# A change to a kernel

A Trainium2 kernel in Tile for eight cores. Each change is traced through the code before it is run; then its result is given, and at the end why.

## The inputs

From the reference program:

~~~python
kernel_name = 'mk_adj_resnorm_d2_adj_r2_5b0937'
~~~

The reference program's inputs, by name, type and shape, before any split over the cores:

~~~text
x: bfloat16 [16, 512, 128]
adj: bfloat16 [512, 512]
L0_gnn_W1: bfloat16 [256, 128]
L0_gnn_b1: bfloat16 [256]
L0_gnn_g1: bfloat16 [256]
L0_gnn_be1: bfloat16 [256]
L0_gnn_W2: bfloat16 [128, 256]
L0_gnn_b2: bfloat16 [128]
L0_gnn_g2: bfloat16 [128]
L0_gnn_be2: bfloat16 [128]
L1_gnn_alpha_train: bfloat16 [512]
L1_gnn_w: bfloat16 [128, 128]
L1_gnn_d: bfloat16 [128]
L1_gnn_fc_in_w: bfloat16 [128, 128]
L1_gnn_fc_in_b: bfloat16 [128]
~~~

## The kernel

This version passes the check below.

~~~python
import concourse.bass as bass
import concourse.tile as tile
from concourse import mybir
from concourse.kernels.custom_comms.operand import DstId, get_peer_info, remote_transfer
from concourse.libnrt import ArmIdentity
from math import comb
BF = mybir.dt.bfloat16
F32 = mybir.dt.float32
ALU = mybir.AluOpType
ACT = mybir.ActivationFunctionType
AX = mybir.AxisListType
EPS = 1e-5
DT = 0.125
SH = 0.125
GROUPS = [list(range(8))]
BY_LOGICAL = {ArmIdentity(k, n=128).logical: ArmIdentity(k, n=128).pa for k in range(128)}
def input_shard_spec():
    return {"x": (("core_a", "core_b", "hbm"), None, None)}
def kernel(tc, ins, outs):
    nc = tc.nc
    out = outs[0]
    V, S, P, T = nc.vector, nc.scalar, nc.gpsimd, nc.tensor
    with tc.sbuf_pool(name="c", bufs=1) as sb, tc.psum_pool(name="pm", bufs=8) as pm:
        def st(shape, dt, name):
            return sb.tile(shape, dt, name=name)
        def bank(nm, dt=F32):
            return pm.tile([128, 512 if dt == F32 else 1024], dt, name=nm, tag="bank")
        wn = st([128, 128], BF, "wn")
        vec = st([8, 128], BF, "vec")
        al = st([128, 4], BF, "al")
        A = st([128, 4, 512], BF, "A")
        X = st([128, 2, 512], BF, "X")
        w1n = st([128, 2, 128], BF, "w1n")
        w2n = st([128, 256], BF, "w2n")
        fcw = st([128, 128], BF, "fcw")
        ident = st([128, 128], BF, "ident")
        ident2 = st([128, 128], BF, "ident2")
        dI = st([128, 128], BF, "dI")
        ones = st([128, 128], BF, "ones")
        mones = st([128, 1], BF, "mones")
        Cb = st([128, 128], BF, "Cb")
        ex1 = st([128, 2, 3], F32, "ex1")
        ex2 = st([128, 3], F32, "ex2")
        ev1 = st([128, 8, 6], F32, "ev1")
        ev2 = st([128, 8, 3], F32, "ev2")
        GX2 = st([128, 8, 4, 64], BF, "GX2")
        GX3 = st([128, 8, 4, 64], BF, "GX3")
        G3 = st([128, 4, 512], BF, "G3")
        GM = st([128, 8, 9, 16], BF, "GM")
        every = [st([128, 8, 512], BF, f"every{b}") for b in range(2)]
        pid = nc.tensor.partition_id()
        pidp = nc.gpsimd.partition_id()
        PQ = st([128, 272], BF, "PQ")
        coefs = sorted({comb(k, j) for k in range(8) for j in range(k + 1)})
        sid = {c: st([128, 128], BF, f"sid{c}") for c in coefs + [9]}
        fcs = {c: st([128, 128], BF, f"fcs{c}") for c in sorted({comb(8, j) for j in range(9)})}
        with tc.collective(replica_groups=GROUPS, shared_outs=[ev1[:], ev2[:], GX2[:], GX3[:], GM[:], every[0][:], every[1][:]], sems=11) as cc, \
                tc.manual_schedule():
            S.preload_act_table_set("natural_log_exp_and_others")
            adj = ins["adj"].rearrange("(p k) m -> p k m", k=4)
            nc.sync.dma_start(A[:, 0:2, :], adj[:, 0:2, :])
            nc.scalar.dma_start(A[:, 2:4, :], adj[:, 2:4, :])
            nc.sync.dma_start(X[:], ins["x"].rearrange("b (p k) d -> p b (k d)", k=4))
            nc.sync.dma_start(w1n[:], ins["L0_gnn_W1"].rearrange("(c p) d -> p c d", c=2))
            nc.sync.dma_start(al[:], ins["L1_gnn_alpha_train"].rearrange("(p k) -> p k", k=4))
            nc.sync.dma_start(wn[:], ins["L1_gnn_w"][:, :])
            nc.sync.dma_start(vec[4:5, :], ins["L1_gnn_d"][:].unsqueeze(0))
            nc.sync.dma_start(vec[0:2, :], ins["L0_gnn_g1"].rearrange("(c p) -> c p", c=2))
            nc.sync.dma_start(vec[2:4, :], ins["L0_gnn_be1"].rearrange("(c p) -> c p", c=2))
            nc.sync.dma_start(vec[5:6, :], ins["L1_gnn_fc_in_b"][:].unsqueeze(0))
            nc.sync.dma_start(vec[6:7, :], ins["L0_gnn_g2"][:].unsqueeze(0))
            nc.sync.dma_start(vec[7:8, :], ins["L0_gnn_be2"][:].unsqueeze(0))
            V.memset(ones[:], 1.0)
            V.memset(mones[:], -1.0)
            V.memset(ex1[:], 1.0)
            V.memset(ex2[:], 1.0)
            eps = st([128, 1], F32, "eps")
            V.memset(eps[:], EPS)
            shb = st([128, 1], F32, "shb")
            V.memset(shb[:], SH)
            P.affine_select(out=ident[:], in_=ones[:], compare_op=ALU.is_equal, fill=0.0, base=0,
                            pattern=[[-1, 128]], channel_multiplier=1)
            nc.gpsimd.dma_start(fcw[:], ins["L1_gnn_fc_in_w"][:, :])
            nc.gpsimd.dma_start(w2n[:], ins["L0_gnn_W2"][:, :])
            pid16 = pidp * 16
            wide = ones[:].unsqueeze(1).to_broadcast([128, 4, 128])
            def warm(n, nm, half=False):
                wb = bank(nm)
                for _ in range(n):
                    T.matmul(wb[:], lhsT=ones[:], rhs=wide, start=True, stop=True)
                if half:
                    T.matmul(wb[:, 0:256], lhsT=ones[:], rhs=wide[:, 0:2, :], start=True, stop=True)
            warm(5, "w0", True)
            A4 = A[:].rearrange("p k (q j) -> p k j q", j=4)
            rs = st([128, 4], F32, "rs")
            junkA = st([128, 512], BF, "junkA")
            Ad = st([128, 4, 128], BF, "Ad")
            dps = bank("dps")
            ats = [bank(f"at{j}", BF) for j in range(4)]
            V.tensor_scalar(Cb[:], ident[:], 1.0 / 128, None, ALU.subtract)
            P.tensor_copy(PQ[:, 0:16], Cb[:, bass.ds(pid16, 16)])
            V.tensor_scalar(dI[:], ident[:], -1.0, None, ALU.mult)
            V.tensor_scalar(ident2[:], ident[:], 2.0, None, ALU.mult)
            sl = list(sid)
            for c in sl[:10]:
                V.tensor_scalar(sid[c][:], Cb[:], DT * c, None, ALU.mult)
            for k in range(4):
                P.affine_select(out=Ad[:, k, :], in_=A4[:, k, k, :], compare_op=ALU.is_equal, fill=0.0, base=0,
                                pattern=[[-1, 128]], channel_multiplier=1)
                if k % 2 == 0:
                    S.activation(junkA[:], A[:, k, :], ACT.Copy, accum_out=rs[:, k:k + 1])
                else:
                    V.tensor_reduce(rs[:, k:k + 1], A[:, k, :], AX.X, ALU.add)
            first = [True]
            def colsum(k):
                for j in range(4):
                    T.matmul(dps[:, j:j + 1], lhsT=A4[:, k, j, :], rhs=ones[:, 0:1], start=first[0], stop=False,
                             skip_group_check=True)
                    first[0] = False
            def tposeA(j, k):
                T.transpose(ats[j][:, k * 128:(k + 1) * 128], A4[:, k, j, :], ident[:])
            for k in range(2):
                colsum(k)
                for j in range(4):
                    tposeA(j, k)
            for k in range(2, 4):
                colsum(k)
            for j in range(4):
                T.matmul(dps[:, j:j + 1], lhsT=Ad[:, j, :], rhs=mones[:], start=False, stop=True, skip_group_check=True)
            for j in range(4):
                for k in range(2, 4):
                    tposeA(j, k)
            deg = st([128, 4], F32, "deg")
            dinv = st([128, 4], F32, "dinv")
            V.scalar_tensor_tensor(deg[:], dps[:, 0:4], 1.0, rs[:, 0:4], ALU.add, ALU.add)
            S.activation(deg[:], deg[:], ACT.Ln)
            ab = st([128, 4], F32, "ab")
            S.activation(dinv[:], deg[:], ACT.Exp, scale=-0.5)
            AT = st([128, 4, 512], BF, "AT")
            Xs = st([128, 2, 4, 128], BF, "Xs")
            Xv = X[:].rearrange("p b (k d) -> p b k d", k=4)
            dR = st([128, 4, 128], BF, "dR")
            def xs(E, b, k):
                E.tensor_scalar(Xs[:, b, k, :], Xv[:, b, k, :], dinv[:, k:k + 1], None, ALU.mult)
            def unself(k):
                P.tensor_tensor(A4[:, k, k, :], A4[:, k, k, :], ident[:], ALU.subtract)
            V.tensor_copy(AT[:, 0, :], ats[0][:, 0:512])
            for k in range(2):
                unself(k)
            for k in range(2):
                S.activation(dR[:, k, :], ident[:], ACT.Copy, scale=dinv[:, k:k + 1])
            for k in range(2, 4):
                V.tensor_scalar(dR[:, k, :], ident[:], dinv[:, k:k + 1], None, ALU.mult)
            for k in range(3):
                xs(V, 0, k)
            xs(P, 0, 3)
            S.copy(AT[:, 1, :], ats[1][:, 0:512])
            S.activation(ab[:], al[:], ACT.Exp, scale=-1.0)
            for j in range(2, 4):
                V.tensor_copy(AT[:, j, :], ats[j][:, 0:512])
            for k in range(2):
                xs(P, 1, k)
            xs(V, 1, 2)
            V.tensor_scalar(ab[:], ab[:], 1.0, 2.0 / DT, ALU.add, ALU.mult)
            xs(V, 1, 3)
            V.reciprocal(ab[:], ab[:])
            G = st([128, 4, 512], BF, "G")
            G4 = G[:].rearrange("p k (q j) -> p k j q", j=4)
            for k in range(2, 4):
                unself(k)
            drow = st([128, 512], F32, "drow")
            aggT = st([128, 2, 512], BF, "aggT")
            wT = st([128, 128], BF, "wT")
            w1T = st([128, 256], BF, "w1T")
            tp = bank("tp", BF)
            T.transpose(tp[:, 256:384], w1n[:, 0, :], ident[:])
            T.transpose(tp[:, 384:512], w1n[:, 1, :], ident[:])
            T.transpose(tp[:, 0:128], wn[:], ident[:])
            agg = [bank("agg0")]
            def agg_id(b, js=range(4)):
                for j in js:
                    T.matmul(agg[b][:, j * 128:(j + 1) * 128], lhsT=Xs[:, b, j, :], rhs=ident[:],
                             start=(j == 0), stop=False, skip_group_check=True)
            def agg_mm(b, j):
                T.matmul(agg[b][:], lhsT=Xs[:, b, j, :], rhs=AT[:, j, :], start=False, stop=(j == 3), skip_group_check=True)
            drp = bank("drp")
            agg_id(0, (0,))
            agg_mm(0, 0)
            T.matmul(drp[:], lhsT=ones[:], rhs=dR[:].rearrange("p k q -> p (k q)"), start=True, stop=True)
            agg_id(0, range(1, 4))
            for j in range(1, 4):
                agg_mm(0, j)
            S.copy(drow[:], drp[:])
            S.copy(w1T[:], tp[:, 256:512])
            for k in range(2):
                S.activation(G[:, k, :], A[:, k, :], ACT.Copy, scale=ab[:, k:k + 1])
            P.tensor_scalar(G[:, 2, :], A[:, 2, :], ab[:, 2:3], None, ALU.mult)
            asum = st([128, 2], F32, "asum")
            ahl = st([128, 2], BF, "ahl")
            def scale_agg(b):
                V.tensor_tensor_reduce(aggT[:, b, :], agg[b][:], drow[:], 1.0, 0.0, ALU.mult, ALU.add, asum[:, b:b + 1])
            fm = st([128, 1], F32, "fm")
            fb = st([128, 1], F32, "fb")
            scale_agg(0)
            V.tensor_scalar(G[:, 3, :], A[:, 3, :], ab[:, 3:4], None, ALU.mult)
            V.tensor_reduce(fm[:], fcw[:], AX.X, ALU.add)
            agg.append(bank("agg1"))
            agg_id(1)
            for j in range(4):
                agg_mm(1, j)
            h1 = {}
            bs = st([128, 2, 2, 6], F32, "bs")
            def do_w1(b):
                for c in (b, 1 - b):
                    h1[c, b] = bank(f"h1{c}{b}")
                    T.matmul(h1[c, b][:], lhsT=w1T[:, c * 128:(c + 1) * 128], rhs=aggT[:, b, :], start=True, stop=True)
            do_w1(0)
            tv = bank("tv", BF)
            T.transpose(tv[:, 0:8], vec[:], ident[0:8, 0:8])
            T.transpose(tv[:, 512:640], w2n[:, 0:128], ident[:])
            T.transpose(tv[:, 640:768], w2n[:, 128:256], ident[:])
            scale_agg(1)
            vc = st([128, 8], F32, "vc")
            ssq = st([128, 2], F32, "ssq")
            junk1 = st([128, 512], BF, "junk1")
            m2 = st([128, 1], F32, "m2")
            S.activation(junk1[:], h1[0, 0][:], ACT.Square, scale=1.0 / 32, accum_out=ssq[:, 0:1])
            S.copy(vc[:], tv[:, 0:8])
            S.copy(wT[:], tp[:, 0:128])
            dc = st([128, 1], F32, "dc")
            wTd = st([128, 128], BF, "wTd")
            do_w1(1)
            V.bn_stats(bs[:, 1, 0, :], h1[1, 0][:])
            P.tensor_tensor(asum[:, 0:1], asum[:, 0:1], asum[:, 1:2], ALU.add)
            P.tensor_copy(ahl[:, 0:1], asum[:, 0:1])
            P.tensor_tensor(ahl[:, 1:2], asum[:, 0:1], ahl[:, 0:1], ALU.subtract)
            P.tensor_scalar(dc[:], vc[:, 4:5], 0.0, 1.0, ALU.max, ALU.min)
            P.tensor_scalar(wTd[:], wT[:], dc[:], None, ALU.mult)
            smp = bank("smp")
            T.matmul(smp[:, 0:1], lhsT=w1T[:, 0:128], rhs=ahl[:, 0:1], start=True, stop=False)
            T.matmul(smp[:, 0:1], lhsT=w1T[:, 0:128], rhs=ahl[:, 1:2], start=False, stop=True)
            S.activation(junk1[:], h1[0, 1][:], ACT.Square, scale=1.0 / 32, accum_out=ssq[:, 1:2])
            S.activation(ex1[:, 0, 1:2], smp[:, 0:1], ACT.Copy, scale=1.0 / 1024)
            S.activation(m2[:], smp[:, 0:1], ACT.Square, scale=1.0 / 1024)
            xtp = bank("xtp", BF)
            for b in range(2):
                for k in range(4):
                    T.transpose(xtp[:, b * 512 + k * 128:b * 512 + (k + 1) * 128], Xv[:, b, k, :], ident[:])
            V.bn_stats(bs[:, 1, 1, :], h1[1, 1][:])
            V.bn_aggr(ex1[:, 1, 1:3], bs[:, 1].rearrange("p b s -> p (b s)"))
            V.scalar_tensor_tensor(ex1[:, 0, 2:3], ssq[:, 0:1], ssq[:, 1:2], m2[:], ALU.add, ALU.subtract)
            inc1 = cc.remote_dma_broadcast_einops(ev1[:], ex1[:].rearrange("p c s -> p (c s)"),
                                                  remote_sem=cc.sems[0], repeat="R p f -> S p R f")
            cc.wait_inc(cc.sems[0], inc1, acquire=[ev1[:]])
            hs = st([128, 2, 2, 512], BF, "hs")
            for c in range(2):
                S.activation(hs[:, c, c, :], h1[c, c][:], ACT.Copy, scale=vc[:, c:c + 1])
            V.tensor_scalar(hs[:, 1, 0, :], h1[1, 0][:], vc[:, 1:2], None, ALU.mult)
            GT = st([128, 4, 512], BF, "GT")
            gs = st([128, 2, 4, 64], BF, "gs")
            gts = [bank(f"gt{h}", BF) for h in range(2)]
            def tposeG(h):
                for jj in range(2):
                    for k in range(4):
                        o = jj * 512 + k * 128
                        T.transpose(gts[h][:, o:o + 128], G4[:, k, h * 2 + jj, :], ident[:])
            def evac_GT(h):
                (V.tensor_copy if h else S.copy)(GT[:, 2 * h:2 * h + 2, :].rearrange("p j n -> p (j n)"), gts[h][:])
            tposeG(0)
            tposeG(1)
            wp = bank("wp")
            T.matmul(wp[:, 0:128], lhsT=wT[:], rhs=wTd[:], start=True, stop=False)
            T.matmul(wp[:, 0:128], lhsT=ident[:], rhs=dI[:], start=False, stop=True)
            D = st([128, 128], BF, "D")
            S.activation(D[:], wp[:, 0:128], ACT.Copy, scale=DT)
            warm(2, "w3")
            D2 = st([128, 128], BF, "D2")
            D4 = PQ[:, 64:192]
            def Pk(k):
                o = 16 * k if k < 4 else 128 + 16 * k
                return PQ[:, o:o + 16]
            P.tensor_scalar(fb[:], vc[:, 5:6], 1.0 / SH, None, ALU.mult)
            P.tensor_tensor(fm[:], fb[:], fm[:], ALU.subtract)
            P.tensor_scalar(fm[:], fm[:], 1.0 / 128, None, ALU.mult)
            for c in fcs:
                P.tensor_scalar(fcs[c][:], fcw[:], fm[:], float(c), ALU.add, ALU.mult)
            for c in sl[10:]:
                P.tensor_scalar(sid[c][:], Cb[:], DT * c, None, ALU.mult)
            def gpow(i):
                gp = bank(f"gp{i}")
                for j in range(4):
                    for k in range(4):
                        rhs = GT[:, k, bass.ds(pid * 64, 64)] if i == 0 else gs[:, 0, k, :]
                        T.matmul(gp[:, j * 64:(j + 1) * 64], lhsT=G4[:, k, j, :], rhs=rhs, start=(k == 0), stop=(k == 3))
                return gp
            p1 = wp
            T.matmul(p1[:, 144:160], lhsT=ident[:], rhs=Pk(0), start=True, stop=False, skip_group_check=True)
            T.matmul(p1[:, 144:160], lhsT=D[:], rhs=Pk(0), start=False, stop=True, skip_group_check=True)
            T.matmul(p1[:, 160:288], lhsT=ident2[:], rhs=D[:], start=False, stop=False, skip_group_check=True)
            T.matmul(p1[:, 160:288], lhsT=D[:], rhs=D[:], start=False, stop=True, skip_group_check=True)
            warm(2, "w4")
            mv1 = st([128, 2, 2], F32, "mv1")
            sd1 = st([128, 2], F32, "sd1")
            rs1 = st([128, 2], F32, "rs1")
            mg1 = st([128, 2], F32, "mg1")
            u1 = st([128, 2], F32, "u1")
            for c in range(2):
                V.bn_aggr(mv1[:, c, :], ev1[:, :, 3 * c:3 * c + 3])
            S.activation(rs1[:], mv1[:, :, 1], ACT.Ln, bias=eps[:])
            V.tensor_tensor(mg1[:], mv1[:, :, 0], vc[:, 0:2], ALU.mult)
            evac_GT(1)
            S.activation(sd1[:], rs1[:], ACT.Exp, scale=0.5)
            S.activation(rs1[:], rs1[:], ACT.Exp, scale=-0.5)
            S.copy(Pk(1), p1[:, 144:160])
            for c in range(2):
                V.scalar_tensor_tensor(u1[:, c:c + 1], sd1[:, c:c + 1], vc[:, 2 + c:3 + c], mg1[:, c:c + 1], ALU.mult, ALU.subtract)
            hT = st([128, 2, 2, 512], BF, "hT")
            w2s = st([128, 256], BF, "w2s")
            o2 = {}
            bs2 = st([128, 2, 6], F32, "bs2")
            def relu(c, b):
                if (c, b) == (0, 1):
                    S.activation(hT[:, c, b, :], h1[c, b][:], ACT.Relu, bias=u1[:, c:c + 1], scale=vc[:, c:c + 1])
                else:
                    V.tensor_scalar(hT[:, c, b, :], hs[:, c, b, :], u1[:, c:c + 1], 0.0, ALU.add, ALU.max)
            def do_w2(b):
                o2[b] = bank(f"o2{b}")
                for c in (b, 1 - b):
                    T.matmul(o2[b][:], lhsT=w2s[:, c * 128:(c + 1) * 128], rhs=hT[:, c, b, :], start=(c == b), stop=(c != b))
            for c in range(2):
                S.activation(w2s[:, c * 128:(c + 1) * 128], tv[:, 512 + c * 128:640 + c * 128], ACT.Copy, scale=rs1[:, c:c + 1])
            relu(0, 0)
            relu(1, 0)
            relu(1, 1)
            relu(0, 1)
            xT = st([128, 2, 512], BF, "xT")
            V.tensor_scalar(xT[:, 0, :], xtp[:, 0:512], vc[:, 7:8], None, ALU.add)
            do_w2(0)
            do_w2(1)
            S.copy(D2[:], p1[:, 160:288])
            p2 = bank("p2")
            T.matmul(p2[:, 0:32], lhsT=ident[:], rhs=PQ[:, 0:32], start=True, stop=False, skip_group_check=True)
            T.matmul(p2[:, 0:32], lhsT=D2[:], rhs=PQ[:, 0:32], start=False, stop=True, skip_group_check=True)
            T.matmul(p2[:, 32:160], lhsT=ident2[:], rhs=D2[:], start=False, stop=False, skip_group_check=True)
            T.matmul(p2[:, 32:160], lhsT=D2[:], rhs=D2[:], start=False, stop=True, skip_group_check=True)
            evac_GT(0)
            S.copy(PQ[:, 32:192], p2[:, 0:160])
            S.activation(xT[:, 1, :], xtp[:, 512:1024], ACT.Identity, bias=vc[:, 7:8])
            gp0 = gpow(0)
            p3 = bank("p3")
            T.matmul(p3[:, 0:64], lhsT=ident[:], rhs=PQ[:, 0:64], start=True, stop=False)
            T.matmul(p3[:, 0:64], lhsT=D4, rhs=PQ[:, 0:64], start=False, stop=True)
            S.copy(PQ[:, 192:256], p3[:, 0:64])
            z = {}
            for b in range(2):
                for h in range(2):
                    z[b, h] = bank(f"z{b}{h}")
            def zx(b):
                for k in range(4):
                    T.matmul(z[b, k // 2][:, (k % 2) * 128:(k % 2 + 1) * 128], lhsT=xT[:, b, k * 128:(k + 1) * 128], rhs=Cb[:],
                             start=(k % 2 == 0), stop=False, skip_group_check=True)
            zx(0)
            zx(1)
            mp = bank("mp")
            def do_M(js):
                for j in js:
                    o = mp[:, j * 16:(j + 1) * 16]
                    for q in range(0, 8 - j):
                        cq = comb(q + j, j)
                        if j == 0 and q == 0:
                            cq = 9
                        T.matmul(o, lhsT=sid[cq][:], rhs=Pk(q), start=False, stop=False, skip_group_check=True)
                    T.matmul(o, lhsT=fcs[comb(8, j)][:], rhs=Pk(8 - j), start=(j == 8), stop=True, skip_group_check=True)
            do_M(range(8, 2, -1))
            V.bn_stats(bs2[:, 0, :], o2[0][:])
            V.bn_stats(bs2[:, 1, :], o2[1][:])
            V.bn_aggr(ex2[:, 1:3], bs2[:].rearrange("p b s -> p (b s)"))
            inc2 = cc.remote_dma_broadcast_einops(ev2[:], ex2[:], remote_sem=cc.sems[1], repeat="R p f -> S p R f")
            cc.wait_inc(cc.sems[1], inc2, acquire=[ev2[:]])
            os2 = st([128, 512], BF, "os2")
            V.tensor_scalar(os2[:], o2[0][:], vc[:, 6:7], None, ALU.mult)
            def Mf(j):
                return GM[:, :, j, :]
            p4 = bank("p4")
            T.matmul(p4[:, 0:16], lhsT=ident[:], rhs=Pk(4), start=True, stop=False)
            T.matmul(p4[:, 0:16], lhsT=D4, rhs=Pk(4), start=False, stop=True)
            mv2 = st([128, 2], F32, "mv2")
            s2 = st([128, 1], F32, "s2")
            mg2 = st([128, 1], F32, "mg2")
            V.bn_aggr(mv2[:], ev2[:])
            V.tensor_tensor(mg2[:], mv2[:, 0:1], vc[:, 6:7], ALU.mult)
            S.activation(s2[:], mv2[:, 1:2], ACT.Ln, bias=eps[:])
            S.activation(s2[:], s2[:], ACT.Exp, scale=-0.5)
            S.copy(gs[:, 0, :, :].rearrange("p j c -> p (j c)"), gp0[:, 0:256])
            incg2 = cc.remote_dma_broadcast_einops(GX2[:].rearrange("p r j c -> p r (j c)"), gs[:, 0].rearrange("p j c -> p (j c)"),
                                                   remote_sem=cc.sems[2], repeat="R p f -> S p R f")
            cc.wait_inc(cc.sems[2], incg2, acquire=[GX2[:]])
            S.copy(Pk(8), p4[:, 0:16])
            oT = st([128, 2, 512], BF, "oT")
            sg2 = st([128, 1], F32, "sg2")
            t2 = st([128, 1], F32, "t2")
            V.tensor_scalar(oT[:, 0, :], os2[:], mg2[:], s2[:], ALU.subtract, ALU.mult)
            V.tensor_tensor(sg2[:], s2[:], vc[:, 6:7], ALU.mult)
            V.tensor_tensor(t2[:], s2[:], mg2[:], ALU.mult)
            def late_oT():
                V.tensor_scalar(oT[:, 1, :], o2[1][:], sg2[:], t2[:], ALU.mult, ALU.subtract)
            def do_z(b):
                for k in range(4):
                    T.matmul(z[b, k // 2][:, (k % 2) * 128:(k % 2 + 1) * 128], lhsT=oT[:, b, k * 128:(k + 1) * 128], rhs=Cb[:],
                             start=False, stop=True, skip_group_check=True)
            def ln_stats(zd, za, ss, b6, ja):
                nd, na = len(zd), len(za)
                for g in range(max(nd, na)):
                    if g < nd:
                        V.bn_stats(b6[:, g, :], zd[g])
                    if g < na:
                        S.activation(ja[:], za[g], ACT.Square, scale=128 ** -0.5, accum_out=ss[:, nd + g, 1:2])
                for g in range(nd):
                    V.bn_aggr(ss[:, g, :], b6[:, g, :])
            def layernorm(zd, za, dst, shift, nm, between=None):
                nd, na = len(zd), len(za)
                ss = st([128, nd + na, 2], F32, f"ss{nm}")
                b6 = st([128, nd, 6], F32, f"b6{nm}")
                ja = st([128, 128], BF, f"ja{nm}")
                ln_stats(zd, za, ss, b6, ja)
                S.activation(ss[:, :, 1], ss[:, :, 1], ACT.Ln, bias=eps[:])
                S.activation(ss[:, :, 1], ss[:, :, 1], ACT.Exp, scale=-0.5)
                if between:
                    between()
                for g in range(max(nd, na)):
                    if g < nd:
                        V.tensor_scalar(dst(g), zd[g], ss[:, g, 1:2], shift, ALU.mult, ALU.add)
                    if g < na:
                        S.activation(dst(nd + g), za[g], ACT.Copy, bias=shift, scale=ss[:, nd + g, 1:2])
            def blk(t, i):
                return t[:, i * 128:(i + 1) * 128]
            y = st([128, 2, 4, 128], BF, "y")
            do_z(0)
            gp1 = gpow(1)
            do_M(range(2, -1, -1))
            between = [late_oT, None]
            for b in range(2):
                if b == 1:
                    do_z(1)
                layernorm([blk(z[b, 0], 0), blk(z[b, 0], 1)], [blk(z[b, 1], 0), blk(z[b, 1], 1)],
                          lambda g: y[:, b, g, :], SH, f"a{b}", between[b])
                if b == 0:
                    S.copy(gs[:, 1, :, :].rearrange("p j c -> p (j c)"), gp1[:, 0:256])
                    incg3 = cc.remote_dma_broadcast_einops(GX3[:].rearrange("p r j c -> p r (j c)"), gs[:, 1].rearrange("p j c -> p (j c)"),
                                                           remote_sem=cc.sems[3], repeat="R p f -> S p R f")
                    cc.wait_inc(cc.sems[3], incg3, acquire=[GX3[:]])
                    Ms = st([128, 144], BF, "Ms")
                    S.copy(Ms[:], mp[:, 0:144])
                    incm = cc.remote_dma_broadcast_einops(GM[:].rearrange("p r j e -> p r (j e)"), Ms[:],
                                                          remote_sem=cc.sems[10], repeat="R p f -> S p R f")
                    cc.wait_inc(cc.sems[10], incm, acquire=[GM[:]])
            U = st([128, 3, 2, 512], BF, "U")
            def do_u(i, b):
                up = bank(f"u{i}{b}")
                for j in range(4):
                    rhs = GT[:, j, :] if i == 1 else GX2[:, :, j, :]
                    T.matmul(up[:], lhsT=y[:, b, j, :], rhs=rhs, start=(j == 0), stop=(j == 3))
                if i == 1:
                    V.tensor_copy(U[:, i, b, :], up[:])
                else:
                    S.copy(U[:, i, b, :], up[:])
            def do_yT(b):
                yp = bank(f"yp{b}", BF)
                for k in range(4):
                    T.transpose(yp[:, k * 128:(k + 1) * 128], y[:, b, k, :], ident[:])
                V.tensor_copy(U[:, 0, b, :], yp[:, 0:512])
            Zp = {}
            Zs = {}
            def reg(stage, b, k):
                if (stage, b) == (0, 1):
                    return blk(Zp[stage, b, k], 0)
                return blk(Zp[stage, b, k // 2], k % 2)
            def do_m(stage, b, ks=range(4), ii=range(3)):
                own = (stage, b) == (0, 1)
                for k in ks:
                    if ii[0] == 0 and (own or k % 2 == 0):
                        Zp[stage, b, k if own else k // 2] = bank(f"Z{stage}{b}{k}")
                for i in ii:
                    for k in ks:
                        T.matmul(reg(stage, b, k), lhsT=U[:, i, b, k * 128:(k + 1) * 128], rhs=Mf(3 * stage + i),
                                 start=((own or k % 2 == 0) and i == 0), stop=(stage == 2 and i == 2), skip_group_check=True)
            def do_app(stage, b, ks=range(4)):
                for k in ks:
                    for j in range(4):
                        T.matmul(reg(stage, b, k), lhsT=G3[:, j, k * 128:(k + 1) * 128], rhs=Zs[stage + 1, b][:, j, :], start=False, stop=(j == 3),
                                 skip_group_check=True)
            def evac(stage, b):
                zs = Zs[stage, b] = st([128, 4, 128], BF, f"Zs{stage}{b}")
                V.tensor_copy(zs[:, 0:2, :].rearrange("p k e -> p (k e)"), Zp[stage, b, 0][:, 0:256])
                S.copy(zs[:, 2:4, :].rearrange("p k e -> p (k e)"), Zp[stage, b, 1][:, 0:256])
            o_sb = [st([128, 4, 128], BF, f"o_sb{b}") for b in range(2)]
            ov = out.rearrange("(r b) (p k) d -> p r b (k d)", b=2, k=4)
            def gather(b, pieces):
                flat = o_sb[b][:].rearrange("p k d -> p (k d)")
                parts = [(1, 4), (4, 8)]
                for arm in tc.SwitchCoreId([mybir.EngineType.Pool, mybir.EngineType.SP], n=128):
                    r = arm.logical % 8
                    pa0 = BY_LOGICAL[arm.logical - r]
                    for lo, hi, *sems in pieces:
                        for (q0, q1), sem in zip(parts, sems):
                            if q0 <= r < q1:
                                cc.remote_dma_fused([remote_transfer(
                                    dst_ids=[DstId(rid=pa0.rid, pnc=pa0.pnc)], dma_engine_mask=get_peer_info(arm.pa, pa0).peer_dma_mask,
                                    remote_sem=cc.sems[sem].sem, src=flat[:, lo:hi], dst=every[b][:, r, lo:hi])])
                    if r == 0:
                        for lo, hi, *sems in pieces:
                            for (q0, q1), sem in zip(parts, sems):
                                total = sum(bin(get_peer_info(BY_LOGICAL[arm.logical + q], pa0).peer_dma_mask).count("1") for q in range(q0, q1))
                                cc.wait_inc(cc.sems[sem], total, acquire=[every[b][:, q0:q1, lo:hi]], expected_ns=1500)
                                nc.sync.dma_start(ov[:, q0:q1, b, lo:hi], every[b][:, q0:q1, lo:hi])
            do_u(1, 0)
            do_yT(0)
            do_u(2, 0)
            do_u(1, 1)
            do_m(2, 0)
            evac(2, 0)
            for j in range(4):
                (P if j < 2 else V).tensor_copy(G3[:, j, :].rearrange("p (r c) -> p r c", r=8), GX3[:, :, j, :])
            do_yT(1)
            do_m(1, 0)
            do_app(1, 0)
            evac(1, 0)
            do_m(0, 0)
            do_app(0, 0)
            ss0 = st([128, 4, 2], F32, "ss0")
            b60 = st([128, 2, 6], F32, "b60")
            ja0 = st([128, 128], BF, "ja0")
            ln_stats([reg(0, 0, 0), reg(0, 0, 1)], [reg(0, 0, 2), reg(0, 0, 3)], ss0, b60, ja0)
            S.activation(ss0[:, :, 1], ss0[:, :, 1], ACT.Ln, bias=eps[:])
            S.activation(ss0[:, :, 1], ss0[:, :, 1], ACT.Exp, scale=-0.5)
            do_u(2, 1)
            for k in range(2):
                V.tensor_scalar(o_sb[0][:, k, :], reg(0, 0, k), ss0[:, k, 1:2], None, ALU.mult)
                S.activation(o_sb[0][:, k + 2, :], reg(0, 0, k + 2), ACT.Copy, scale=ss0[:, k + 2, 1:2])
            nc.sync.dma_start(ov[:, 0, 0, :], o_sb[0][:].rearrange("p k d -> p (k d)"))
            gather(0, [(0, 512, 4, 5)])
            do_m(2, 1, ii=(0, 1))
            do_m(1, 1, ii=(0, 1))
            do_m(2, 1, ii=(2,))
            evac(2, 1)
            do_m(1, 1, ii=(2,))
            do_m(0, 1, ii=(0,))
            do_app(1, 1)
            evac(1, 1)
            do_m(0, 1, ii=(1, 2))
            do_app(0, 1)
            ssf = st([128, 4, 2], F32, "ssf")
            b6f = st([128, 4, 6], F32, "b6f")
            def f_std(h):
                sv = ssf[:, 2 * h:2 * h + 2, 1]
                S.activation(sv, sv, ACT.Ln, bias=eps[:])
                S.activation(sv, sv, ACT.Exp, scale=-0.5)
            def f_norm(k):
                if k % 2 == 0:
                    V.tensor_scalar(o_sb[1][:, k, :], reg(0, 1, k), ssf[:, k, 1:2], None, ALU.mult)
                else:
                    S.activation(o_sb[1][:, k, :], reg(0, 1, k), ACT.Copy, scale=ssf[:, k, 1:2])
            V.bn_stats(b6f[:, 0, :], reg(0, 1, 0))
            S.activation(ja0[:], reg(0, 1, 1), ACT.Square, scale=128 ** -0.5, accum_out=ssf[:, 1, 1:2])
            V.bn_aggr(ssf[:, 0, :], b6f[:, 0, :])
            f_std(0)
            for k in (2, 3):
                V.bn_stats(b6f[:, k, :], reg(0, 1, k))
            f_norm(0)
            f_norm(1)
            for k in (2, 3):
                V.bn_aggr(ssf[:, k, :], b6f[:, k, :])
            f_std(1)
            f_norm(2)
            f_norm(3)
            nc.sync.dma_start(ov[:, 0, 1, :], o_sb[1][:].rearrange("p k d -> p (k d)"))
            gather(1, [(0, 256, 6, 7), (256, 512, 8, 9)])
~~~

## The check

Each version is built for the chip and then run in the instruction-level simulator with its race detector on. The run must end, and the outputs must be finite and agree with the reference within bounds. A version can fail by a data race, a semaphore race, a deadlock, NaN or inf, wrong values, a read of memory that it has not written, or a refusal by the build. The simulator fills memory that was never written with NaN and refuses most reads of bytes that still belong to an earlier tile. Tile gives a tile its slot at its first write; tiles of one tag take their slots in the order in which the code first writes them, while other ready work may be reordered; a deadlock over slots is found when the kernel is built. The race detector takes semaphore waits and drains, with what follows from them, as order. Queue order serves between TensorE's matmuls and transposes, except in the row-tile case below; on another engine it does not order a compute instruction's write after an earlier compute instruction's read, whatever the distance. It also counts as data races, when nothing orders them, two engines on one PSUM bank and 32-partition quadrant, reads included; two matmuls from different row tiles of one tiling mode into one bank and quadrant; and two Pool instructions in which different Q7 cores both read or both write the same 16 partitions, the cores being counted from each operand's start partition. A wait on an engine's compute instruction covers its earlier compute instructions. Most reads of SBUF or PSUM bytes last written under another tensor's name are refused, padding included.

## Change 1, to the kernel above

~~~diff
--- before.py
+++ after.py
@@ -56,13 +56,13 @@
         fcs = {c: st([128, 128], BF, f"fcs{c}") for c in sorted({comb(8, j) for j in range(9)})}
         with tc.collective(replica_groups=GROUPS, shared_outs=[ev1[:], ev2[:], GX2[:], GX3[:], GM[:], every[0][:], every[1][:]], sems=11) as cc, \
                 tc.manual_schedule():
-            S.preload_act_table_set("natural_log_exp_and_others")
+            S.preload_act_table_set("abs_reciprocal_sqrt_and_small")
             adj = ins["adj"].rearrange("(p k) m -> p k m", k=4)
             nc.sync.dma_start(A[:, 0:2, :], adj[:, 0:2, :])
             nc.scalar.dma_start(A[:, 2:4, :], adj[:, 2:4, :])
+            nc.sync.dma_start(al[:], ins["L1_gnn_alpha_train"].rearrange("(p k) -> p k", k=4))
             nc.sync.dma_start(X[:], ins["x"].rearrange("b (p k) d -> p b (k d)", k=4))
             nc.sync.dma_start(w1n[:], ins["L0_gnn_W1"].rearrange("(c p) d -> p c d", c=2))
-            nc.sync.dma_start(al[:], ins["L1_gnn_alpha_train"].rearrange("(p k) -> p k", k=4))
             nc.sync.dma_start(wn[:], ins["L1_gnn_w"][:, :])
             nc.sync.dma_start(vec[4:5, :], ins["L1_gnn_d"][:].unsqueeze(0))
             nc.sync.dma_start(vec[0:2, :], ins["L0_gnn_g1"].rearrange("(c p) -> c p", c=2))
@@ -76,8 +76,8 @@
             V.memset(ex2[:], 1.0)
             eps = st([128, 1], F32, "eps")
             V.memset(eps[:], EPS)
-            shb = st([128, 1], F32, "shb")
-            V.memset(shb[:], SH)
+            re = st([128, 4], F32, "re")
+            V.memset(re[:], 0.36787944117144233)
             P.affine_select(out=ident[:], in_=ones[:], compare_op=ALU.is_equal, fill=0.0, base=0,
                             pattern=[[-1, 128]], channel_multiplier=1)
             nc.gpsimd.dma_start(fcw[:], ins["L1_gnn_fc_in_w"][:, :])
@@ -133,9 +133,8 @@
             deg = st([128, 4], F32, "deg")
             dinv = st([128, 4], F32, "dinv")
             V.scalar_tensor_tensor(deg[:], dps[:, 0:4], 1.0, rs[:, 0:4], ALU.add, ALU.add)
-            S.activation(deg[:], deg[:], ACT.Ln)
             ab = st([128, 4], F32, "ab")
-            S.activation(dinv[:], deg[:], ACT.Exp, scale=-0.5)
+            S.activation(dinv[:], deg[:], ACT.Abs_reciprocal_sqrt)
             AT = st([128, 4, 512], BF, "AT")
             Xs = st([128, 2, 4, 128], BF, "Xs")
             Xv = X[:].rearrange("p b (k d) -> p b k d", k=4)
@@ -145,8 +144,8 @@
             def unself(k):
                 P.tensor_tensor(A4[:, k, k, :], A4[:, k, k, :], ident[:], ALU.subtract)
             V.tensor_copy(AT[:, 0, :], ats[0][:, 0:512])
-            for k in range(2):
-                unself(k)
+            P.tensor_tensor(ab[:], re[:], al[:], ALU.pow)
+            unself(0)
             for k in range(2):
                 S.activation(dR[:, k, :], ident[:], ACT.Copy, scale=dinv[:, k:k + 1])
             for k in range(2, 4):
@@ -155,7 +154,6 @@
                 xs(V, 0, k)
             xs(P, 0, 3)
             S.copy(AT[:, 1, :], ats[1][:, 0:512])
-            S.activation(ab[:], al[:], ACT.Exp, scale=-1.0)
             for j in range(2, 4):
                 V.tensor_copy(AT[:, j, :], ats[j][:, 0:512])
             for k in range(2):
@@ -166,7 +164,7 @@
             V.reciprocal(ab[:], ab[:])
             G = st([128, 4, 512], BF, "G")
             G4 = G[:].rearrange("p k (q j) -> p k j q", j=4)
-            for k in range(2, 4):
+            for k in (2, 1, 3):
                 unself(k)
             drow = st([128, 512], F32, "drow")
             aggT = st([128, 2, 512], BF, "aggT")
@@ -194,7 +192,6 @@
             S.copy(w1T[:], tp[:, 256:512])
             for k in range(2):
                 S.activation(G[:, k, :], A[:, k, :], ACT.Copy, scale=ab[:, k:k + 1])
-            P.tensor_scalar(G[:, 2, :], A[:, 2, :], ab[:, 2:3], None, ALU.mult)
             asum = st([128, 2], F32, "asum")
             ahl = st([128, 2], BF, "ahl")
             def scale_agg(b):
@@ -202,8 +199,8 @@
             fm = st([128, 1], F32, "fm")
             fb = st([128, 1], F32, "fb")
             scale_agg(0)
-            V.tensor_scalar(G[:, 3, :], A[:, 3, :], ab[:, 3:4], None, ALU.mult)
-            V.tensor_reduce(fm[:], fcw[:], AX.X, ALU.add)
+            for k in range(2, 4):
+                V.tensor_scalar(G[:, k, :], A[:, k, :], ab[:, k:k + 1], None, ALU.mult)
             agg.append(bank("agg1"))
             agg_id(1)
             for j in range(4):
@@ -256,6 +253,7 @@
             for c in range(2):
                 S.activation(hs[:, c, c, :], h1[c, c][:], ACT.Copy, scale=vc[:, c:c + 1])
             V.tensor_scalar(hs[:, 1, 0, :], h1[1, 0][:], vc[:, 1:2], None, ALU.mult)
+            V.tensor_reduce(fm[:], fcw[:], AX.X, ALU.add)
             GT = st([128, 4, 512], BF, "GT")
             gs = st([128, 2, 4, 64], BF, "gs")
             gts = [bank(f"gt{h}", BF) for h in range(2)]
@@ -300,20 +298,18 @@
             T.matmul(p1[:, 160:288], lhsT=D[:], rhs=D[:], start=False, stop=True, skip_group_check=True)
             warm(2, "w4")
             mv1 = st([128, 2, 2], F32, "mv1")
-            sd1 = st([128, 2], F32, "sd1")
+            bv1 = st([128, 2], F32, "bv1")
             rs1 = st([128, 2], F32, "rs1")
             mg1 = st([128, 2], F32, "mg1")
             u1 = st([128, 2], F32, "u1")
             for c in range(2):
                 V.bn_aggr(mv1[:, c, :], ev1[:, :, 3 * c:3 * c + 3])
-            S.activation(rs1[:], mv1[:, :, 1], ACT.Ln, bias=eps[:])
+            S.activation(rs1[:], mv1[:, :, 1], ACT.Abs_reciprocal_sqrt, bias=eps[:])
             V.tensor_tensor(mg1[:], mv1[:, :, 0], vc[:, 0:2], ALU.mult)
-            evac_GT(1)
-            S.activation(sd1[:], rs1[:], ACT.Exp, scale=0.5)
-            S.activation(rs1[:], rs1[:], ACT.Exp, scale=-0.5)
+            V.scalar_tensor_tensor(bv1[:], mv1[:, :, 1], EPS, vc[:, 2:4], ALU.add, ALU.mult)
             S.copy(Pk(1), p1[:, 144:160])
             for c in range(2):
-                V.scalar_tensor_tensor(u1[:, c:c + 1], sd1[:, c:c + 1], vc[:, 2 + c:3 + c], mg1[:, c:c + 1], ALU.mult, ALU.subtract)
+                V.scalar_tensor_tensor(u1[:, c:c + 1], bv1[:, c:c + 1], rs1[:, c:c + 1], mg1[:, c:c + 1], ALU.mult, ALU.subtract)
             hT = st([128, 2, 2, 512], BF, "hT")
             w2s = st([128, 256], BF, "w2s")
             o2 = {}
@@ -334,7 +330,6 @@
             relu(1, 1)
             relu(0, 1)
             xT = st([128, 2, 512], BF, "xT")
-            V.tensor_scalar(xT[:, 0, :], xtp[:, 0:512], vc[:, 7:8], None, ALU.add)
             do_w2(0)
             do_w2(1)
             S.copy(D2[:], p1[:, 160:288])
@@ -345,7 +340,7 @@
             T.matmul(p2[:, 32:160], lhsT=D2[:], rhs=D2[:], start=False, stop=True, skip_group_check=True)
             evac_GT(0)
             S.copy(PQ[:, 32:192], p2[:, 0:160])
-            S.activation(xT[:, 1, :], xtp[:, 512:1024], ACT.Identity, bias=vc[:, 7:8])
+            S.activation(xT[:].rearrange("p b n -> p (b n)"), xtp[:], ACT.Identity, bias=vc[:, 7:8])
             gp0 = gpow(0)
             p3 = bank("p3")
             T.matmul(p3[:, 0:64], lhsT=ident[:], rhs=PQ[:, 0:64], start=True, stop=False)
@@ -372,6 +367,7 @@
                         T.matmul(o, lhsT=sid[cq][:], rhs=Pk(q), start=False, stop=False, skip_group_check=True)
                     T.matmul(o, lhsT=fcs[comb(8, j)][:], rhs=Pk(8 - j), start=(j == 8), stop=True, skip_group_check=True)
             do_M(range(8, 2, -1))
+            evac_GT(1)
             V.bn_stats(bs2[:, 0, :], o2[0][:])
             V.bn_stats(bs2[:, 1, :], o2[1][:])
             V.bn_aggr(ex2[:, 1:3], bs2[:].rearrange("p b s -> p (b s)"))
@@ -389,8 +385,7 @@
             mg2 = st([128, 1], F32, "mg2")
             V.bn_aggr(mv2[:], ev2[:])
             V.tensor_tensor(mg2[:], mv2[:, 0:1], vc[:, 6:7], ALU.mult)
-            S.activation(s2[:], mv2[:, 1:2], ACT.Ln, bias=eps[:])
-            S.activation(s2[:], s2[:], ACT.Exp, scale=-0.5)
+            S.activation(s2[:], mv2[:, 1:2], ACT.Abs_reciprocal_sqrt, bias=eps[:])
             S.copy(gs[:, 0, :, :].rearrange("p j c -> p (j c)"), gp0[:, 0:256])
             incg2 = cc.remote_dma_broadcast_einops(GX2[:].rearrange("p r j c -> p r (j c)"), gs[:, 0].rearrange("p j c -> p (j c)"),
                                                    remote_sem=cc.sems[2], repeat="R p f -> S p R f")
@@ -423,8 +418,7 @@
                 b6 = st([128, nd, 6], F32, f"b6{nm}")
                 ja = st([128, 128], BF, f"ja{nm}")
                 ln_stats(zd, za, ss, b6, ja)
-                S.activation(ss[:, :, 1], ss[:, :, 1], ACT.Ln, bias=eps[:])
-                S.activation(ss[:, :, 1], ss[:, :, 1], ACT.Exp, scale=-0.5)
+                S.activation(ss[:, :, 1], ss[:, :, 1], ACT.Abs_reciprocal_sqrt, bias=eps[:])
                 if between:
                     between()
                 for g in range(max(nd, na)):
@@ -531,8 +525,7 @@
             b60 = st([128, 2, 6], F32, "b60")
             ja0 = st([128, 128], BF, "ja0")
             ln_stats([reg(0, 0, 0), reg(0, 0, 1)], [reg(0, 0, 2), reg(0, 0, 3)], ss0, b60, ja0)
-            S.activation(ss0[:, :, 1], ss0[:, :, 1], ACT.Ln, bias=eps[:])
-            S.activation(ss0[:, :, 1], ss0[:, :, 1], ACT.Exp, scale=-0.5)
+            S.activation(ss0[:, :, 1], ss0[:, :, 1], ACT.Abs_reciprocal_sqrt, bias=eps[:])
             do_u(2, 1)
             for k in range(2):
                 V.tensor_scalar(o_sb[0][:, k, :], reg(0, 0, k), ss0[:, k, 1:2], None, ALU.mult)
@@ -553,8 +546,7 @@
             b6f = st([128, 4, 6], F32, "b6f")
             def f_std(h):
                 sv = ssf[:, 2 * h:2 * h + 2, 1]
-                S.activation(sv, sv, ACT.Ln, bias=eps[:])
-                S.activation(sv, sv, ACT.Exp, scale=-0.5)
+                S.activation(sv, sv, ACT.Abs_reciprocal_sqrt, bias=eps[:])
             def f_norm(k):
                 if k % 2 == 0:
                     V.tensor_scalar(o_sb[1][:, k, :], reg(0, 1, k), ssf[:, k, 1:2], None, ALU.mult)
~~~

### Trace

1. The hunks, in order.
- The preloaded table set changes name, and the `al` load moves ahead of `X`.
- `shb` is replaced by `re` [128,4] F32, filled with 0.3679.
- `deg` Ln followed by Exp becomes one `Abs_reciprocal_sqrt` into `dinv`.
- `ab` is now `P.tensor_tensor(ab, re, al, pow)`, and the ScalarE Exp is gone. `unself` now runs in order 0, 2, 1, 3.
- `G[:, 2]` moves from Pool to VectorE, and the `fm` reduction moves after `hs`.
- `sd1` is replaced by `bv1`. `evac_GT(1)` leaves the `rs1` block and reappears after `do_M(range(8, 2, -1))`, which touches `GT[:, 2:4]` and bank tile `gt1`.
- `xT` becomes one ScalarE write of 1024 columns.
- The remaining Ln/Exp pairs (`s2`, `layernorm`, `ss0`, `f_std`) become single activations.

2. Degree and alpha. Does `dinv` still equal deg^-0.5? The degree is a positive row and column sum plus one, so the absolute value changes nothing. For `ab`, `re` is 1/e, and (1/e)^alpha is exp(-alpha), the value the removed Exp produced. The later `V.tensor_scalar(ab[:], ab[:], 1.0, 2.0 / DT, ...)` and reciprocal are unchanged. `re` is filled by `V.memset(re[:], ...)` and `al` by its DMA, both before the read. All operands are in SBUF, so Pool may touch them. The Trainium skill does not say whether Pool takes `pow` or what this table set holds; nothing printed refuses either.

3. `unself` order. Rows 0, 2, 1, 3 of `A4` are each corrected once. `G[:, k, :]` for k = 0, 1 on ScalarE and k = 2, 3 on VectorE are all issued after the loop `for k in (2, 1, 3)`. The `colsum` and transposes that need the uncorrected `A` come earlier in the code, and Tile tracks these dependencies.

4. `shb` and `fm`. No printed line reads `shb`; `layernorm` takes the float `SH`. `V.tensor_reduce(fm[:], fcw[:], ...)` still stands ahead of `P.tensor_tensor(fm[:], fb[:], fm[:], ...)`, so `fm` is written before Pool reads it.

5. Batch-norm algebra. `bv1` is (var + EPS)·be and `u1` is `bv1`·`rs1` − `mg1`. Since (var + eps)·rstd is the standard deviation, `u1` equals the old sd·be − mean·g. `mv1[:, :, 1]` and `vc[:, 2:4]` are both [128,2]. The arithmetic agrees.

6. `xT`. `xtp` is 1024 bf16, or 2048 bytes, one bank; both halves are transposed into it before the copy. The single Identity with bias `vc[:, 7:8]` writes both batches, ahead of `zx(0)`. Complete.

7. The moved evacuation. `evac_GT(h)` writes `GT[:, 2 * h:2 * h + 2, :]`, so h = 0 covers k = 0, 1 and h = 1 covers k = 2, 3. Who reads `GT` between the old place and the new one? The code order is now:
- `evac_GT(0)`
- `S.copy(PQ[:, 32:192], ...)`
- the `xT` activation
- `gp0 = gpow(0)`
- p3, `zx`, `do_M(range(8, 2, -1))`
- `evac_GT(1)`

8. Running `gpow(0)` by hand. The loops are j = 0..3 and k = 0..3, with `rhs = GT[:, k, bass.ds(pid * 64, 64)] if i == 0`.
- Trip j = 0, k = 0 reads `GT[:, 0, ...]`, written by `evac_GT(0)`. Trip k = 1 is likewise written.
- Trip j = 0, k = 2 reads `GT[:, 2, ...]`. Its only writer in the printed code is `evac_GT(1)`, which is issued later. Trip k = 3 has the same fault.
- j = 1, 2, 3 repeat it, up to j = 3, k = 3.

9. Could Tile still put the write first? It takes dependencies from the order in which the instructions are traced. Here the read comes first, so the edge is write-after-read: the VectorE copy waits for the matmuls. The reordering freedom covers ready work, and this copy is held behind `gpow(0)`. `GT` is a `bufs=1` tile under its own name, and no memset or earlier copy fills columns k = 2, 3. The bytes are therefore unwritten on every schedule and every core, since `pid` only selects 64 columns.

10. Bank tag, eight slots. Does the late release of `gt1` block the build? Before `mp` is first written, the tiles that can still be live are `o20`, `o21`, `gt1`, `gp0` (its `gs` copy comes later) and the four `z` tiles, which is eight. `mp` is a ninth and must wait for a release. The nearest is `evac_GT(1)`, which depends on `gt1` and on the `GT` readers in `gpow(0)`, and on nothing in `mp`. It can be scheduled as ready work on VectorE while `mp` waits, so no cycle is forced. Before the move `gt1` was already free and eight sufficed. A strictly in-order build would stall here, so this stays a lesser possibility.

11. The remaining normalizations. `s2`, `layernorm`, `ss0` and `f_std` each replace Ln and Exp(-0.5) with one activation using bias `eps`, in place on the same views. Their readers follow unchanged.

12. Weighing. The fault met on every schedule is the read of `GT[:, 2]` and `GT[:, 3]` in `gpow(0)` before `evac_GT(1)` writes them. The NaN filling would also spread through `gp0` to `gs`, `GX2` and the output, but the unwritten read is the cause and comes first. The slot squeeze around `mp` ranks second, as possible but not forced. The forecast is a failure by a read of never-written memory.

Verdict before the run: it reads memory that it has not written, or goes out of bounds (chance of passing: 3 in 100).

### Result

The version read memory that it had not written, or went out of bounds.

~~~text
concourse.bass_interp.WorkerFailure: Worker process crashed during simulation: 1 (exit code 1), 2 (exit code 1), 3 (exit code 1), 4 (exit code 1), 5 (exit code 1), 6 (exit code 1), 7 (exit code 1), 8 (exit code 1)
Worker 1 raised RuntimeError: Attempt to read data for sbuf tensor GT_374 (id: 77) accessed memory that's uninitialized
(The other workers' errors are in this exception's `raised`, and on stderr.)
~~~

## Trying a fix

Step 8 already found this fault. The message's sbuf tensor `GT_374` is the tile `GT`, and the read is that of `gpow(0)` at k = 2. The repair must put `evac_GT(1)` ahead of `gp0 = gpow(0)`; a place beside `evac_GT(0)` still leaves it behind the relus.

~~~diff
--- before.py
+++ after.py
@@ -340,4 +340,5 @@
             T.matmul(p2[:, 32:160], lhsT=D2[:], rhs=D2[:], start=False, stop=True, skip_group_check=True)
             evac_GT(0)
+            evac_GT(1)
             S.copy(PQ[:, 32:192], p2[:, 0:160])
             S.activation(xT[:].rearrange("p b n -> p (b n)"), xtp[:], ACT.Identity, bias=vc[:, 7:8])
@@ -368,5 +369,4 @@
                     T.matmul(o, lhsT=fcs[comb(8, j)][:], rhs=Pk(8 - j), start=(j == 8), stop=True, skip_group_check=True)
             do_M(range(8, 2, -1))
-            evac_GT(1)
             V.bn_stats(bs2[:, 0, :], o2[0][:])
             V.bn_stats(bs2[:, 1, :], o2[1][:])
~~~

Both halves of `GT` are written before any matmul of `gpow(0)` reads them. Up to `p2` the bank tiles that can be live are `xtp`, `gt0`, `gt1`, `wp`, `o20`, `o21` and `p2`, which is seven; at `mp` they are `o20`, `o21`, `gp0`, four `z` tiles and `mp`, which is eight. The remaining risk is a fault that the early crash hid, in the Pool `pow` or the new activation. Chance of passing: 88 in 100.

The patched version passed the check.

The pass confirms that `GT[:, 2]` and `GT[:, 3]` were all that `gpow(0)` lacked; the patched version was not run on a chip. The patch cures the fault. It gives up the move past `gpow(0)`, but stays behind the relus. The place in the `rs1` block would also do. The forecast's "Up to `p2`" list of seven fits `p2` itself: at `o20`, `tv` and `h1[0, 1]` can also be live. Its list at `mp` leaves out `p3`: the first matmul into `mp` reads `Pk(0)`, which does not wait for `S.copy(PQ[:, 192:256], p3[:, 0:64])`. So `p3` can be live as a ninth tile, and `mp` then waits for that copy, which does not depend on `mp`.

## Why change 1 failed

Tile takes a dependency from the order in which the code traces two instructions, so a copy traced after a read can only wait for it and cannot supply it. Before change 1, `evac_GT(1)` stood in the `rs1` block, ahead of the read.

A chip would be harmed (not run): by the code, the matmuls would multiply whatever SBUF held there, and `gp0` feeds `gs`, `GX2` and the output.

The trace in hindsight. Steps 7 to 9 decided it, and they hold: the split of `GT` by h, the k = 2 read, and the write-after-read edge.

By the code, step 11 is wrong on one detail that does not matter to the result: the `s2` activation reads `mv2[:, 1:2]` and writes `s2`, so it is not in place.

Step 2 left `pow` on Pool and the contents of the new table set open. The failing and the patched version share those lines, so the pass settles them for the simulator's check only, not for a chip.

Step 10's slot squeeze around `mp` did not stop the build, since the failing run reached simulation. Its list of eight also leaves out `p3`, which can be live until its copy into `PQ`. The patched version reads `gts[1]` before `gpow(0)`, so `gt1` no longer adds to the count at `mp`.

To carry over. When a copy that fills part of a multi-slice tile is moved later, list every loop that reads the tile and check that each slice index still has a writer traced before the first read of that slice.
